# A change to a kernel

A Trainium2 kernel in Tile. Each change is traced through the code before it is run; then its result is given, and at the end why.

## The inputs

From the reference program:

~~~python
kernel_name = 'mk_adaln_ffn_d1_seqx_r2_e0f863'
~~~

The reference program's inputs, by name, type and shape:

~~~text
x: float32 [16, 512, 512]
itok_B_0_2: int32 [16]
L0_cond_W1: float32 [512, 128]
L0_cond_b1: float32 [128]
L0_cond_v: float32 [128]
L0_ffn_ln_gamma: float32 [512]
L0_ffn_ln_beta: float32 [512]
L0_ffn_fc1_q: int32 [512, 2048]
L0_ffn_fc1_scales: float32 [4, 2048]
L0_ffn_fc1_bias: float32 [2048]
L0_ffn_fc2_q: int32 [2048, 512]
L0_ffn_fc2_scales: float32 [16, 512]
L0_ffn_fc2_bias: float32 [512]
~~~

## The kernel

This version passes the check below.

~~~python
from contextlib import ExitStack
import concourse.bass as bass
import concourse.tile as tile
from concourse import mybir
from concourse.masks import make_identity
from concourse._compat import with_exitstack
F32 = mybir.dt.float32
F32R = mybir.dt.float32r
I32 = mybir.dt.int32
AF = mybir.ActivationFunctionType
ALU = mybir.AluOpType
AX = mybir.AxisListType
PSUM = bass.MemoryType.PSUM
DRAM = bass.MemoryType.DRAM
BIG = 1.0e30
EPS = 1.0e-5
P = 128
LAG = 16
BURST = (30, 32)
SLOTS = {
    "t0": -4, "t1": 0, "t2": 4, "t3": 6,
    "xf0": -3, "xf1": 1, "xf2": 5, "xf3": 7,
    "xTh0": -2, "xTh1": 2, "xTh2": 6, "xTh3": 8,
    "xTl0": 0, "xTl1": 4, "xTl2": 7, "xTl3": 9,
    "cp0": 9, "cp1": 10, "cp2": 11, "cp3": 12,
    "th": 13, "sp": 14, "ms": 14, "sr": 15, "sa": 16, "pm": 16, "sm": 18, "sd": 18, "pen": 19, "m1": 20, "m2": 22, "cc": 23, "mx": 24, "sc": 26, "dg": 28,
    "xh0": 19, "xh1": 24, "xh2": 27, "xh3": 30,
    "xl0": 19, "xl1": 24, "xl2": 27, "xl3": 30,
    "exp": 29, "e1": 31, "zp": 33, "zf": 34, "zs": 34, "dh": 33, "dl": 36, "cs": 35, "cl": 38, "vf": 39, "vs": 40, "zq": 40, "zc": 41, "rr": 41,
    "vp0": 35, "vp1": 36, "vp2": 37, "vp3": 38,
    "up0": 42, "up1": 44, "up2": 46, "up3": 48,
    "u0": 43, "u1": 45, "u2": 47, "u3": 49,
    "bn0": 44, "bn1": 46, "bn2": 48, "bn3": 50,
    "kk": 51, "k2": 53,
    "hn0": 53, "hn1": 53, "hn2": 54, "hn3": 54,
    "ht0": 56, "ht1": 58, "ht2": 62, "ht3": 66,
    "hf0": 57, "hf1": 59, "hf2": 63, "hf3": 67,
    "hh0": 58, "hh1": 61, "hh2": 64, "hh3": 68,
    "hl0": 60, "hl1": 64, "hl2": 66, "hl3": 69,
    "xb0": 66, "xb1": 67, "xb2": 70, "xb3": 71,
    "rs0": 70, "rs1": 72, "rs2": 74, "rs3": 76,
}
@with_exitstack
def pooled_ffn_kernel(ctx, tc, x, itok, w1c, b1c, vc, gamma, beta, q1, s1, b1, q2, s2, b2, out):
    nc = tc.nc
    NB, S, D = x.shape
    A = w1c.shape[1]
    F = q1.shape[1]
    NC = S // P
    ND = D // P
    NF = F // P
    assert A == P and S == 512 and D == 512
    const = ctx.enter_context(tc.tile_pool(name="const", bufs=1))
    wpool = ctx.enter_context(tc.tile_pool(name="weights", bufs=1))
    sb = ctx.enter_context(tc.tile_pool(name="work", bufs=1))
    ps = ctx.enter_context(tc.tile_pool(name="psum", bufs=1, space=PSUM))
    dr = ctx.enter_context(tc.tile_pool(name="scratch", bufs=1, space=DRAM))
    V = nc.vector
    G = nc.gpsimd
    AC = nc.scalar
    PE = nc.tensor
    def tmp(name, n=512, dt=F32):
        return sb.tile([P, n], dt, tag="tmp", bufs=6, name=name)
    def misc(name):
        return ps.tile([P, 512], F32, tag="misc", bufs=1, name=name)
    xt = {}
    def load_x(b):
        xt[b] = [sb.tile([P, D], F32, tag="x", bufs=12, name=f"x_{b}_{c}") for c in range(NC)]
        for c in range(NC):
            nc.sync.dma_start(out=xt[b][c], in_=x[b, c * P:(c + 1) * P, :])
    load_x(0)
    ident = const.tile([P, P], F32, name="ident")
    make_identity(nc, ident)
    NR1 = ND * NF
    rows = tmp("rows")[:, 0:P]
    r0 = {}
    at = 0
    for name, ap, n in (("gamma", gamma, ND), ("beta", beta, ND), ("b1", b1, NF), ("b1c", b1c, 1), ("v", vc, 1)):
        nc.scalar.dma_start(out=rows[at:at + n, :], in_=ap.rearrange("(r p) -> r p", p=P))
        r0[name] = at
        at += n
    nc.scalar.dma_start(out=rows[at:at + NR1, :], in_=s1.rearrange("g (c p) -> (g c) p", p=P))
    r0["s1"] = at
    at += NR1
    tp = misc("tp")
    PE.transpose(tp[:, 0:at], rows[0:at, :], ident[0:at, 0:at])
    cols = const.tile([P, at], F32, name="cols")
    V.tensor_copy(cols, tp[:, 0:at])
    def col(name, i=0, n=1):
        return cols[:, r0[name] + i:r0[name] + i + n]
    rat1 = const.tile([P, (ND - 1) * NF], F32, name="rat1")
    V.reciprocal(rat1, col("s1", NF, (ND - 1) * NF))
    V.tensor_tensor(rat1, rat1, col("s1", 0, (ND - 1) * NF), ALU.mult)
    w1cf = [tmp(f"w1cf{g}") for g in range(1)]
    w1f = w1cf[0]
    nc.scalar.dma_start(out=w1f.rearrange("p (k a) -> p k a", k=ND), in_=w1c.rearrange("(k p) a -> p k a", p=P))
    wch = const.tile([P, ND * A], F32R, name="wch")
    wcl = const.tile([P, ND * A], F32R, name="wcl")
    V.tensor_copy(wch, w1f)
    V.tensor_tensor(wcl, w1f, wch.bitcast(F32), ALU.subtract)
    vrep = const.tile([P, P], F32, name="vrep")
    V.tensor_scalar(vrep, ident, 0.0, col("v"), ALU.mult, ALU.add)
    onesf = const.tile([P, 2], F32, name="onesf")
    G.memset(onesf, 1.0)
    ones = const.tile([P, 2], F32R, name="ones")
    V.tensor_copy(ones, onesf)
    K = const.tile([P, P], F32, name="K")
    K2 = const.tile([P, P], F32, name="K2")
    G.iota(K, pattern=[[-1, P]], base=0, channel_multiplier=1, allow_small_or_imprecise_dtypes=True)
    V.tensor_scalar(K2, K, 0.0, None, ALU.is_lt)
    V.tensor_scalar(K, K, 0.0, None, ALU.is_gt)
    V.tensor_tensor(K, K, K2, ALU.subtract)
    V.tensor_tensor(K2, K, K, ALU.mult)
    pf = const.tile([P, 8], F32, name="pf")
    G.iota(pf[:, 0:1], pattern=[[0, 1]], base=0, channel_multiplier=1, allow_small_or_imprecise_dtypes=True)
    V.tensor_scalar(pf[:, 1:2], pf[:, 0:1], 32.0, None, ALU.is_ge)
    for t in (64.0, 96.0):
        V.tensor_scalar(pf[:, 2:3], pf[:, 0:1], t, None, ALU.is_ge)
        V.tensor_tensor(pf[:, 1:2], pf[:, 1:2], pf[:, 2:3], ALU.add)
    V.scalar_tensor_tensor(pf[:, 3:4], pf[:, 1:2], -32.0, pf[:, 0:1], ALU.mult, ALU.add)
    j4 = const.tile([P, NC], F32, name="j4")
    G.iota(j4, pattern=[[1, NC]], base=0, channel_multiplier=0, allow_small_or_imprecise_dtypes=True)
    sel = const.tile([P, NC], F32, name="sel")
    V.tensor_scalar(sel, j4, pf[:, 3:4], None, ALU.is_equal)
    Lm = const.tile([P, NC], F32, name="Lm")
    Um = const.tile([P, NC], F32, name="Um")
    Rm = const.tile([P, NC], F32, name="Rm")
    V.tensor_scalar(Lm, j4, pf[:, 3:4], None, ALU.is_gt)
    V.tensor_scalar(Um, j4, pf[:, 3:4], None, ALU.is_lt)
    V.tensor_scalar(pf[:, 4:5], pf[:, 3:4], float(NC), None, ALU.is_lt)
    V.tensor_scalar(Um, Um, pf[:, 4:5], None, ALU.mult)
    V.tensor_tensor(Rm, Lm, Um, ALU.add)
    V.tensor_scalar(Rm, Rm, -BIG, BIG, ALU.mult, ALU.add)
    iti = const.tile([P, NB], I32, name="iti")
    nc.scalar.dma_start(out=iti, in_=itok.rearrange("(o n) -> o n", o=1).to_broadcast((P, NB)))
    gt = const.tile([P, NB], F32, name="gt")
    V.tensor_copy(gt, iti)
    is0 = const.tile([P, NB], F32, name="is0")
    is1 = const.tile([P, NB], F32, name="is1")
    isc = const.tile([P, NB], F32, name="isc")
    V.tensor_scalar(is0, gt, 0.0, None, ALU.is_equal)
    V.tensor_scalar(is1, gt, 1.0, None, ALU.is_equal)
    V.tensor_tensor(isc, is0, is1, ALU.add)
    al = const.tile([P, NB], F32, name="al")
    be = const.tile([P, NB], F32, name="be")
    kd = const.tile([P, NB], F32, name="kd")
    V.tensor_copy(kd, isc)
    V.tensor_scalar(isc, isc, -1.0, 1.0, ALU.mult, ALU.add)
    V.scalar_tensor_tensor(al, kd, 0.5, isc, ALU.mult, ALU.subtract)
    V.tensor_tensor(be, is0, is1, ALU.subtract)
    nL = const.tile([P, NB], F32, name="nL")
    nU = const.tile([P, NB], F32, name="nU")
    nD = const.tile([P, NB], F32, name="nD")
    kL = const.tile([P, NB], F32, name="kL")
    kU = const.tile([P, NB], F32, name="kU")
    V.tensor_scalar(nL, is1, -BIG, None, ALU.mult)
    V.tensor_scalar(nU, is0, -BIG, None, ALU.mult)
    V.tensor_scalar(nD, isc, -BIG, None, ALU.mult)
    V.tensor_scalar(kL, is1, -1.0, 1.0, ALU.mult, ALU.add)
    V.tensor_scalar(kU, is0, -1.0, 1.0, ALU.mult, ALU.add)
    V.tensor_scalar(al, al, BIG, None, ALU.mult)
    V.tensor_scalar(be, be, 0.5 * BIG, None, ALU.mult)
    V.tensor_scalar(isc, isc, BIG, None, ALU.mult)
    jn = const.tile([P, NC], F32, name="jn")
    G.iota(jn, pattern=[[P, NC]], base=0, channel_multiplier=1, allow_small_or_imprecise_dtypes=True)
    jr = const.tile([P, NC], F32, name="jr")
    V.tensor_scalar(jr, jn, -1.0, float(S - 1), ALU.mult, ALU.add)
    cnt = const.tile([P, NB * NC], F32, name="cnt")
    penc = const.tile([P, NB * NC], F32, name="penc")
    scr = const.tile([P, NB * NC], F32, name="scr")
    bc = lambda t: t.rearrange("p (b o) -> p b o", o=1).to_broadcast((P, NB, NC))
    cb = lambda t: t.rearrange("p (o c) -> p o c", o=1).to_broadcast((P, NB, NC))
    v3 = lambda t: t.rearrange("p (b c) -> p b c", c=NC)
    V.tensor_tensor(v3(cnt), cb(jn), bc(kL), ALU.mult)
    V.tensor_tensor(v3(scr), cb(jr), bc(kU), ALU.mult)
    V.tensor_tensor(cnt, cnt, scr, ALU.add)
    V.tensor_tensor(v3(cnt), v3(cnt), bc(kd), ALU.add)
    V.tensor_tensor(v3(penc), cb(Lm), bc(nL), ALU.mult)
    V.tensor_tensor(v3(scr), cb(Um), bc(nU), ALU.mult)
    V.tensor_tensor(penc, penc, scr, ALU.add)
    V.tensor_tensor(v3(penc), v3(penc), cb(Rm), ALU.subtract)
    b2h = const.tile([P, D], F32, name="b2h")
    nc.scalar.dma_start(out=b2h, in_=b2.rearrange("(o n) -> o n", o=1).to_broadcast((P, D)))
    G.tensor_scalar(b2h, b2h, 0.5, 0.0, ALU.mult, ALU.add)
    mhalf = const.tile([P, NC], F32, name="mhalf")
    G.memset(mhalf, -0.5)
    e1 = const.tile([P, NC * P], F32R, name="e1")
    G.memset(e1.bitcast(F32), 0.0)
    rho = wpool.tile([P, NF, D], F32, name="rho")
    Q1 = [[wpool.tile([P, 512], F32R, name=f"q1_{g}_{n}") for n in range(F // 512)] for g in range(ND)]
    Q2 = [wpool.tile([P, D], F32R, name=f"q2_{f}") for f in range(NF)]
    hh, hl = {}, {}
    def prep(b, slots, misc, H):
        X = xt[b]
        T = {}
        todo = []
        when = {}
        def op(name, deps, fn):
            at = max([slots[name]] + [when[d] for d in deps])
            when[name] = at
            todo.append((at, len(todo), name, fn))
        c4 = lambda ap: ap.rearrange("p (c l) -> p c l", c=NC)
        blk = lambda ap, c: ap[:, c * P:(c + 1) * P]
        def high(dst, src, eng=None):
            eng = eng or H
            if eng is G:
                G.tensor_scalar(dst, src, 1.0, 0.0, ALU.mult, ALU.add)
            elif eng is V:
                V.tensor_copy(dst, src)
            else:
                AC.copy(dst, src)
        def low(dst, src, hi, eng=V):
            eng.tensor_tensor(dst, src, hi.bitcast(F32), ALU.subtract)
        def ftile(name, dt=F32R):
            T[name] = sb.tile([P, D], dt, tag="xs", bufs=8, name=f"{name}_{b}")
            return T[name]
        def t2(name, n=512):
            T[name] = tmp(f"{name}_{b}", n)
            return T[name]
        def small(name, n, dt=F32):
            T[name] = sb.tile([P, n], dt, tag=name, bufs=2, name=f"{name}_{b}")
            return T[name]
        def bank(name):
            T[name] = misc(f"{name}_{b}")
            return T[name]
        for d in range(ND):
            def f(d=d):
                t = bank(f"t{d}")
                for c in range(NC):
                    PE.transpose(blk(t, c), blk(X[c], d), ident)
            op(f"t{d}", (), f)
            op(f"xf{d}", (f"t{d}",), lambda d=d: AC.copy(t2(f"xf{d}"), T[f"t{d}"]))
            op(f"xTh{d}", (f"xf{d}",), lambda d=d: high(ftile(f"xTh{d}"), T[f"xf{d}"]))
            op(f"xTl{d}", (f"xTh{d}",), lambda d=d: low(ftile(f"xTl{d}"), T[f"xf{d}"], T[f"xTh{d}"]))
        for d in range(ND):
            def f(d=d):
                cp = T["cp"] if d else bank("cp")
                PE.matmul(cp, blk(wch, d), T[f"xTh{d}"], start=d == 0, stop=False)
                PE.matmul(cp, blk(wcl, d), T[f"xTh{d}"], start=False, stop=False)
                PE.matmul(cp, blk(wch, d), T[f"xTl{d}"], start=False, stop=d == ND - 1)
            op(f"cp{d}", (f"xTl{d}",) + ((f"cp{d - 1}",) if d else ()), f)
        op("th", ("cp3",), lambda: AC.activation(t2("th"), T["cp"], AF.Tanh, bias=col("b1c")))
        op("sp", ("th",), lambda: PE.matmul(bank("sp"), vrep, T["th"], start=True, stop=True))
        def f():
            G.memset(t2("pm", 513)[:, 0:1], -BIG)
            G.memset(t2("sm", 513)[:, 512:513], -BIG)
        op("ms", ("sp",), f)
        op("sr", ("sp",), lambda: AC.copy(t2("sr"), T["sp"]))
        op("sa", ("sr",), lambda: AC.activation(t2("sa"), T["sp"], AF.Identity, bias=nD[:, b:b + 1]))
        op("pm", ("sr", "ms"), lambda: V.tensor_tensor_scan(T["pm"][:, 1:513], T["sr"], T["sr"], -BIG, ALU.max, ALU.max))
        op("sm", ("sr", "ms"), lambda: V.tensor_tensor_scan(T["sm"][:, 0:512][:, ::-1], T["sr"][:, ::-1], T["sr"][:, ::-1], -BIG, ALU.max, ALU.max))
        op("sd", ("sr",), lambda: G.affine_select(c4(t2("sd")), c4(T["sr"]), pattern=[[0, NC], [-1, P]], compare_op=ALU.is_equal, fill=0.0, base=0, channel_multiplier=1))
        def f():
            pen = sb.tile([P, P], F32, tag="pen", bufs=1, name=f"pen_{b}")
            T["pen"] = pen
            V.tensor_scalar(pen, K2, al[:, b:b + 1], isc[:, b:b + 1], ALU.mult, ALU.add)
            V.scalar_tensor_tensor(pen, K, be[:, b:b + 1], pen, ALU.mult, ALU.add)
        op("pen", (), f)
        op("m1", ("pm", "sa"), lambda: V.scalar_tensor_tensor(T["sa"], T["pm"][:, 0:512], nL[:, b:b + 1], T["sa"], ALU.add, ALU.max))
        op("m2", ("sm", "m1"), lambda: V.scalar_tensor_tensor(T["sa"], T["sm"][:, 1:513], nU[:, b:b + 1], T["sa"], ALU.add, ALU.max))
        op("cc", ("m2",), lambda: G.tensor_tensor(c4(t2("cc")), c4(T["sa"]), penc[:, b * NC:(b + 1) * NC].rearrange("p (c o) -> p c o", o=1).to_broadcast((P, NC, P)), ALU.subtract))
        op("dg", ("m2", "pen"), lambda: V.tensor_tensor(c4(t2("dg")), c4(T["sa"]), T["pen"].rearrange("p (o l) -> p o l", o=1).to_broadcast((P, NC, P)), ALU.add))
        def f():
            mx = small("mx", 24)
            V.tensor_reduce(mx[:, 4:8], c4(T["sr"]), AX.X, ALU.max)
            V.tensor_tensor(mx[:, 16:20], mx[:, 4:8], sel, ALU.mult)
            V.tensor_reduce(mx[:, 20:21], mx[:, 16:20], AX.X, ALU.add)
        op("mx", ("sr",), f)
        def f():
            mx = T["mx"]
            V.tensor_reduce(mx[:, 0:4], c4(T["sd"]), AX.X, ALU.add)
            V.tensor_tensor(mx[:, 8:12], mx[:, 0:4], mx[:, 4:8], ALU.subtract)
        op("sc", ("sd", "mx"), f)
        for c in range(NC):
            op(f"xh{c}", (f"cp{c}",), lambda c=c: high(ftile(f"xh{c}"), X[c]))
            op(f"xl{c}", (f"xh{c}",), lambda c=c: low(ftile(f"xl{c}"), X[c], T[f"xh{c}"], G))
        def f():
            mx, cc, dg = T["mx"], T["cc"], T["dg"]
            AC.activation(mx[:, 12:16], mx[:, 8:12], AF.Exp)
            AC.activation(cc, cc, AF.Exp, bias=mx[:, 20:21], scale=-1.0)
            for c in range(NC):
                AC.activation(blk(dg, c), blk(dg, c), AF.Exp, bias=mx[:, c:c + 1], scale=-1.0)
        op("exp", ("sc", "cc", "dg"), f)
        e13 = lambda r: e1[:, r * 32:r * 32 + 3 * (P + 1) + 1:P + 1]
        def f():
            ex = T["mx"][:, 12:16]
            for r in range(3):
                V.tensor_copy(e13(r), ex)
            V.tensor_tensor(e13(3), ex, e13(0).bitcast(F32), ALU.subtract)
        op("e1", ("exp",), f)
        def f():
            zp = bank("zp")
            for c in range(NC):
                PE.matmul(zp[:, 0:2], blk(e1, c), ones, start=c == 0, stop=c == NC - 1)
        op("zp", ("e1",), f)
        op("zf", ("zp",), lambda: AC.copy(small("zf", 2), T["zp"][:, 0:2]))
        def f():
            zs, zf = small("zs", 2, F32R), T["zf"]
            V.tensor_copy(zs, zf)
            low(zs[64:96, :], zf[64:96, :], zs[64:96, :])
        op("zs", ("zf",), f)
        def one(name, dt=F32R):
            T[name] = sb.tile([P, S], dt, tag=name, bufs=1, name=f"{name}_{b}")
            return T[name]
        op("dh", ("exp",), lambda: high(one("dh"), T["dg"]))
        op("dl", ("dh",), lambda: low(one("dl"), T["dg"], T["dh"]))
        op("cs", ("exp",), lambda: high(one("cs"), T["cc"]))
        op("cl", ("cs",), lambda: low(T["cs"][32:64, :], T["cc"][32:64, :], T["cs"][32:64, :]))
        for c in range(NC):
            def f(c=c):
                vp = T["vp"] if c else bank("vp")
                PE.matmul(vp, blk(e1, c), T[f"xh{c}"], start=c == 0, stop=False)
                PE.matmul(vp, blk(e1, c), T[f"xl{c}"], start=False, stop=c == NC - 1)
            op(f"vp{c}", ("e1", f"xl{c}") + ((f"vp{c - 1}",) if c else ()), f)
        op("vf", ("vp3",), lambda: AC.copy(t2("vf"), T["vp"]))
        def f():
            vs, vf = one("vs"), T["vf"]
            high(vs, vf, V)
            low(vs[64:96, :], vf[64:96, :], vs[64:96, :])
        op("vs", ("vf",), f)
        def f():
            zq = bank("zq")
            for c in range(NC):
                z2 = zq[:, 2 * c:2 * c + 2]
                PE.matmul(z2, blk(T["dh"], c), ones, start=True, stop=False)
                PE.matmul(z2, blk(T["dl"], c), ones, start=False, stop=False)
                PE.matmul(z2, blk(T["cs"], c), T["zs"], start=False, stop=True)
        op("zq", ("dl", "cl", "zs"), f)
        op("zc", ("zq",), lambda: AC.copy(small("zc", 8), T["zq"][:, 0:8]))
        def f():
            sm4 = small("sm4", 12)
            V.tensor_tensor(sm4[:, 0:4], T["zc"][:, 0:8:2], cnt[:, b * NC:(b + 1) * NC], ALU.mult)
            V.reciprocal(sm4[:, 0:4], sm4[:, 0:4])
        op("rr", ("zc",), f)
        for c in range(NC):
            def f(c=c):
                up = bank(f"up{c}")
                PE.matmul(up, blk(T["dh"], c), T[f"xh{c}"], start=True, stop=False)
                PE.matmul(up, blk(T["dl"], c), T[f"xh{c}"], start=False, stop=False)
                PE.matmul(up, blk(T["dh"], c), T[f"xl{c}"], start=False, stop=False)
                PE.matmul(up, blk(T["cs"], c), T["vs"], start=False, stop=True)
            op(f"up{c}", ("dl", "cl", "vs", f"xl{c}"), f)
            op(f"u{c}", (f"up{c}",), lambda c=c: AC.copy(t2(f"u{c}"), T[f"up{c}"]))
            def f(c=c):
                mv = T["mv"] if c else small("mv", 2 * NC)
                bs = sb.tile([P, 6], F32, tag="bs", bufs=2, name=f"bs_{b}_{c}")
                V.bn_stats(bs, T[f"u{c}"])
                V.bn_aggr(mv[:, 2 * c:2 * c + 2], bs)
            op(f"bn{c}", (f"u{c}",) + ((f"bn{c - 1}",) if c else ()), f)
        def f():
            sm4 = T["sm4"]
            rr, r2, kk = sm4[:, 0:4], sm4[:, 4:8], sm4[:, 8:12]
            V.tensor_tensor(r2, rr, rr, ALU.mult)
            V.tensor_tensor(r2, r2, T["mv"][:, 1:8:2], ALU.mult)
            V.tensor_scalar(r2, r2, EPS, None, ALU.add)
            G.tensor_tensor(kk, r2, mhalf, ALU.pow)
        op("kk", ("rr", "bn3"), f)
        op("k2", ("kk",), lambda: V.tensor_tensor(T["sm4"][:, 8:12], T["sm4"][:, 8:12], T["sm4"][:, 0:4], ALU.mult))
        for c in range(NC):
            op(f"hn{c}", ("k2",), lambda c=c: V.tensor_scalar(ftile(f"hn{c}", F32), T[f"u{c}"], T["mv"][:, 2 * c:2 * c + 1], T["sm4"][:, 8 + c:9 + c], ALU.subtract, ALU.mult))
        hh[b], hl[b] = [None] * ND, [None] * ND
        for d in range(ND):
            def f(d=d):
                t = bank(f"ht{d}")
                for c in range(NC):
                    PE.transpose(blk(t, c), blk(T[f"hn{c}"], d), ident)
            op(f"ht{d}", ("hn0", "hn1", "hn2", "hn3"), f)
            op(f"hf{d}", (f"ht{d}",), lambda d=d: AC.activation(t2(f"hf{d}"), T[f"ht{d}"], AF.Identity, scale=col("gamma", d)))
            def f(d=d):
                hh[b][d] = sb.tile([P, S], F32R, tag="hh", bufs=5, name=f"hh_{b}_{d}")
                high(hh[b][d], T[f"hf{d}"])
            op(f"hh{d}", (f"hf{d}",), f)
            def f(d=d):
                hl[b][d] = sb.tile([P, S], F32R, tag="hl", bufs=5, name=f"hl_{b}_{d}")
                low(hl[b][d], T[f"hf{d}"], hh[b][d])
            op(f"hl{d}", (f"hh{d}",), f)
        for c in range(NC):
            op(f"xb{c}", (f"xl{c}",), lambda c=c: G.tensor_tensor(X[c], X[c], b2h, ALU.add))
            op(f"rs{c}", (f"xb{c}", f"u{c}", "rr"), lambda c=c: V.scalar_tensor_tensor(X[c], T[f"u{c}"], T["sm4"][:, c:c + 1], X[c], ALU.mult, ALU.add))
        return sorted(todo, key=lambda o: o[:2])
    ybank = {}
    yhl = {}
    zbank = {}
    def fc1_slot(t):
        g = (-t) % 4
        Fi = (t - 3 * g) // 4
        if Fi < 0 or Fi >= NB * NF:
            return
        b, f = divmod(Fi, NF)
        if g == 0:
            ybank[Fi] = ps.tile([P, S], F32, tag="y", bufs=3, name=f"yp_{Fi}")
        yp = ybank[Fi]
        w = Q1[g][f // 4][:, (f % 4) * P:(f % 4 + 1) * P]
        PE.matmul(yp, w, hh[b][g], start=g == 0, stop=False, skip_group_check=g > 0)
        PE.matmul(yp, w, hl[b][g], start=False, stop=True, skip_group_check=g > 0)
        if g < ND - 1:
            i = g * NF + f
            if BURST[0] <= t % 64 < BURST[1]:
                V.tensor_scalar(yp, yp, rat1[:, i:i + 1], None, ALU.mult)
            else:
                AC.activation(yp, yp, AF.Identity, scale=rat1[:, i:i + 1])
        else:
            y = sb.tile([P, S], F32, tag="yf", bufs=2, name=f"yf_{Fi}")
            yh = sb.tile([P, S], F32R, tag="yh", bufs=3, name=f"yh_{Fi}")
            yl = sb.tile([P, S], F32R, tag="yl", bufs=3, name=f"yl_{Fi}")
            AC.activation(y, yp, AF.Silu, scale=col("s1", (ND - 1) * NF + f), bias=bias1[:, f:f + 1])
            G.tensor_scalar(yh, y, 1.0, 0.0, ALU.mult, ALU.add)
            G.tensor_tensor(yl, y, yh.bitcast(F32), ALU.subtract)
            yhl[Fi] = (yh, yl)
            del ybank[Fi]
    def fc2_slot(t):
        Fi, tt = divmod(t - LAG, 4)
        if Fi < 0 or Fi >= NB * NF:
            return
        b, f = divmod(Fi, NF)
        if f == 0 and tt % 2 == 0:
            zbank[tt // 2] = ps.tile([P, 2, D], F32, tag=f"z{tt // 2}", bufs=1, name=f"z_{Fi}_{tt}")
        z = zbank[tt // 2]
        yh, yl = yhl[Fi]
        w = slice(tt * P, (tt + 1) * P)
        PE.matmul(z[:, tt % 2, :], yh[:, w], Q2[f], start=f == 0, stop=False, skip_group_check=f > 0)
        PE.matmul(z[:, tt % 2, :], yl[:, w], Q2[f], start=False, stop=True, skip_group_check=f > 0)
        if tt % 2:
            if f < NF - 1:
                V.tensor_tensor(z, z, rho[:, f:f + 1, :].to_broadcast((P, 2, D)), ALU.mult)
            else:
                for i in range(2):
                    c = tt - 1 + i
                    zt = tmp(f"zt_{b}_{c}")
                    V.tensor_tensor(zt, z[:, i, :], rho[:, NF - 1, :], ALU.mult)
                    (G if i else V).tensor_tensor(xt[b][c], xt[b][c], zt, ALU.add)
                    nc.sync.dma_start(out=out[b, c * P:(c + 1) * P, :], in_=xt[b][c])
    def step(gen, until):
        if gen[0] is None:
            return
        while gen[1] <= until:
            try:
                gen[1] = next(gen[0])
            except StopIteration:
                gen[0] = None
                return
    NPN = 512 // P
    NN = F // 512
    bh = const.tile([P, 2 * ND], F32R, name="bh")
    bh2 = bh.rearrange("p (g t) -> p g t", t=2)
    V.tensor_copy(bh2[:, :, 0], col("beta", 0, ND))
    V.tensor_tensor(bh2[:, :, 1], col("beta", 0, ND), bh2[:, :, 0].bitcast(F32), ALU.subtract)
    bias1 = const.tile([P, NF], F32, name="bias1")
    stage = {}
    def load_weights(n):
        for key, src in [((1, g, n), q1[g * P:(g + 1) * P, n * 512:(n + 1) * 512]) for g in range(ND)] + \
                [((2, f), q2[f * P:(f + 1) * P, :]) for f in range(n * NPN, (n + 1) * NPN)]:
            stage[key] = sb.tile([P, 512], I32, tag="x", bufs=12, name="st")
            nc.sync.dma_start(out=stage[key], in_=src)
    def convert(eng, *key):
        dst = Q1[key[1]][key[2]] if key[0] == 1 else Q2[key[1]]
        if eng is V:
            V.tensor_scalar(dst, stage[key], -128.0, None, ALU.add)
        else:
            G.tensor_scalar(dst, stage[key], 1.0, -128.0, ALU.mult, ALU.add)
    def beta_products(n, bank):
        bp = bank(f"bp{n}")
        for f in range(NPN):
            for g in range(ND):
                i = f * ND + g
                PE.matmul(bp[:, 2 * i:2 * i + 2], Q1[g][n][:, f * P:(f + 1) * P], bh[:, 2 * g:2 * g + 2], start=True, stop=True)
        return bp
    def beta_bias(n, bp):
        lo, hi = n * NPN, (n + 1) * NPN
        bq = sb.tile([P, NPN * ND], F32, tag="bq", bufs=1, name="bq")
        V.tensor_reduce(bq, bp[:, 0:2 * NPN * ND].rearrange("p (i t) -> p i t", t=2), AX.X, ALU.add)
        b3 = bq.rearrange("p (f g) -> p f g", g=ND)
        V.tensor_tensor(b3, b3, col("s1", 0, ND * NF).rearrange("p (g f) -> p f g", g=ND)[:, lo:hi, :], ALU.mult)
        V.tensor_reduce(bias1[:, lo:hi], b3, AX.X, ALU.add)
        V.tensor_tensor(bias1[:, lo:hi], bias1[:, lo:hi], col("b1", lo, NPN), ALU.add)
    W = NF * D // P
    flat = s2.rearrange("g (q w) -> (g q) w", w=W)
    sn = const.tile([P, W], F32, name="sn")
    sd = const.tile([P, W], F32, name="sd")
    G.memset(sd, 2.0)
    nc.scalar.dma_start(out=sn, in_=flat)
    nc.scalar.dma_start(out=sd[0:P - P // NF, :], in_=flat[P // NF:P, :])
    ra = sb.tile([P, D], F32, tag="hl", bufs=5, name="ra")
    rh = sb.tile([P, D], F32R, tag="vs", bufs=1, name="rh")
    rl = sb.tile([P, D], F32R, tag="hh", bufs=5, name="rl")
    G.memset(ra, 0.0)
    idr = const.tile([P, NF], F32R, name="idr")
    V.tensor_copy(idr, ident[:, 0:NF])
    V.reciprocal(sd, sd)
    V.tensor_tensor(sn, sn, sd, ALU.mult)
    nc.scalar.dma_start(out=ra[0:NF, :], in_=sn)
    def ratios():
        V.tensor_copy(rh, ra)
        V.tensor_tensor(rl, ra, rh.bitcast(F32), ALU.subtract)
    def spread(f):
        t = ps.tile([P, 2, D], F32, tag=f"z{f // 2 % 2}", bufs=1, name=f"rho{f}")
        for i in range(2):
            one = idr[:, f + i:f + i + 1].to_broadcast((P, P))
            PE.matmul(t[:, i, :], one, rh, start=True, stop=False)
            PE.matmul(t[:, i, :], one, rl, start=False, stop=True)
        AC.copy(rho[:, f:f + 2, :], t)
    turn = [0]
    def anybank(name):
        turn[0] += 1
        tag, n = (("misc", 1), ("y", 3), ("y", 3), ("y", 3))[turn[0] % 4]
        return ps.tile([P, 512], F32, tag=tag, bufs=n, name=name)
    queue = []
    def later(at, fn):
        queue.append((at, len(queue), fn))
    with tc.manual_schedule():
        load_weights(0)
        if NB > 1:
            load_x(1)
        for n in range(1, NN):
            load_weights(n)
        for g in range(ND):
            convert(G, 1, g, 0)
        hooks = {
            "xTl3": [ratios] + [lambda f=f: convert(V, 2, f) for f in range(NPN)] + [lambda g=g: convert(V, 1, g, 1) for g in range(ND)] + [lambda f=f: convert(V, 2, f) for f in range(NPN, 2 * NPN)],
            "cp3": [lambda: bps.append(beta_products(0, anybank)), lambda: spread(0), lambda: spread(2)],
            "sa": [lambda f=f: spread(f) for f in range(4, NF, 2)],
            "dg": [lambda: beta_bias(0, bps[0])],
        }
        bps = []
        for _, k, name, fn in prep(0, dict.fromkeys(SLOTS, 0), anybank, AC):
            if name[:2] in ("xb", "rs"):
                later(SLOTS[name] - 64, fn)
            else:
                fn()
                for h in hooks.get(name, ()):
                    h()
        for n in range(1, NN):
            at = (3, 18, 30)[n - 1]
            if n > 1:
                for i in range(ND):
                    later(at - 12 + 2 * i, lambda i=i, n=n: convert((V, G)[i % 2], 1, i, n))
                    later(at - 4 + 2 * i, lambda i=i, n=n: convert((V, G)[i % 2], 2, n * NPN + i))
            later(at, lambda n=n: bps.append(beta_products(n, misc)))
            later(at + 1, lambda n=n: beta_bias(n, bps[n]))
        first = min(SLOTS.values())
        for t in range(first, NB * 64 + LAG):
            i = t % 64
            if i == LAG + 10 and t // 64 + 2 < NB:
                load_x(t // 64 + 2)
            nb, r = divmod(t - first, 64)
            if r == 0:
                if nb + 1 < NB:
                    for at, k, _, fn in prep(nb + 1, SLOTS, misc, G):
                        later(at + nb * 64, fn)
                queue.sort(key=lambda o: o[0])
            fc1_slot(t)
            fc2_slot(t)
            while queue and queue[0][0] <= t:
                queue.pop(0)[2]()
_INS = ['x', 'itok_B_0_2', 'L0_cond_W1', 'L0_cond_b1', 'L0_cond_v', 'L0_ffn_ln_gamma', 'L0_ffn_ln_beta', 'L0_ffn_fc1_q', 'L0_ffn_fc1_scales', 'L0_ffn_fc1_bias', 'L0_ffn_fc2_q', 'L0_ffn_fc2_scales', 'L0_ffn_fc2_bias']
def build(arrays):
    import concourse.bacc as _bacc
    nc = _bacc.Bacc("TRN2", target_bir_lowering=False, num_devices=1)
    args = []
    for name in _INS:
        a = arrays[f"in_{name}_dram"]
        args.append(nc.dram_tensor(f"in_{name}_dram", a.shape, mybir.dt.from_np(a.dtype), kind="ExternalInput").ap())
    args.append(nc.dram_tensor("out_0_dram", arrays["in_x_dram"].shape, F32, kind="ExternalOutput").ap())
    with tile.TileContext(nc) as tc:
        pooled_ffn_kernel(tc, *args)
    return nc
def kernel(**inputs):
    import numpy as _np
    from concourse.bass_utils import run_bass_kernel_spmd as _run
    arrays = {f"in_{name}_dram": _np.ascontiguousarray(inputs[name]) for name in _INS}
    nc = build(arrays)
    r = _run(nc, [arrays], core_ids=[0])
    return r.results[0]["out_0_dram"]
~~~

## The check

Each version is built for the chip and then run in the instruction-level simulator with its race detector on. The run must end, and the outputs must be finite and agree with the reference within bounds. A version can fail by a data race, a semaphore race, a deadlock, NaN or inf, wrong values, a read of memory that it has not written, or a refusal by the build. The simulator fills memory that was never written with NaN and refuses most reads of bytes that still belong to an earlier tile. Tile gives a tile its slot at its first write; tiles of one tag take their slots in the order in which the code first writes them, while other ready work may be reordered; a deadlock over slots is found when the kernel is built.

## Change 1, to the kernel above

~~~diff
--- before.py
+++ after.py
@@ -212,7 +212,8 @@
         def low(dst, src, hi, eng=V):
             eng.tensor_tensor(dst, src, hi.bitcast(F32), ALU.subtract)
         def ftile(name, dt=F32R):
-            T[name] = sb.tile([P, D], dt, tag="xs", bufs=8, name=f"{name}_{b}")
+            tag, n = ("hh" if name[1] == "h" else "hl", 5) if b == 0 and name[0] == "x" and name[1] != "T" else ("xs", 8)
+            T[name] = sb.tile([P, D], dt, tag=tag, bufs=n, name=f"{name}_{b}")
             return T[name]
         def t2(name, n=512):
             T[name] = tmp(f"{name}_{b}", n)
@@ -258,7 +259,7 @@
         op("pen", (), f)
         op("m1", ("pm", "sa"), lambda: V.scalar_tensor_tensor(T["sa"], T["pm"][:, 0:512], nL[:, b:b + 1], T["sa"], ALU.add, ALU.max))
         op("m2", ("sm", "m1"), lambda: V.scalar_tensor_tensor(T["sa"], T["sm"][:, 1:513], nU[:, b:b + 1], T["sa"], ALU.add, ALU.max))
-        op("cc", ("m2",), lambda: G.tensor_tensor(c4(t2("cc")), c4(T["sa"]), penc[:, b * NC:(b + 1) * NC].rearrange("p (c o) -> p c o", o=1).to_broadcast((P, NC, P)), ALU.subtract))
+        op("cc", ("m2",), lambda: (V if b == 0 else G).tensor_tensor(c4(t2("cc")), c4(T["sa"]), penc[:, b * NC:(b + 1) * NC].rearrange("p (c o) -> p c o", o=1).to_broadcast((P, NC, P)), ALU.subtract))
         op("dg", ("m2", "pen"), lambda: V.tensor_tensor(c4(t2("dg")), c4(T["sa"]), T["pen"].rearrange("p (o l) -> p o l", o=1).to_broadcast((P, NC, P)), ALU.add))
         def f():
             mx = small("mx", 24)
@@ -272,7 +273,7 @@
             V.tensor_tensor(mx[:, 8:12], mx[:, 0:4], mx[:, 4:8], ALU.subtract)
         op("sc", ("sd", "mx"), f)
         for c in range(NC):
-            op(f"xh{c}", (f"cp{c}",), lambda c=c: high(ftile(f"xh{c}"), X[c]))
+            op(f"xh{c}", (f"cp{c}",) if b else (), lambda c=c: high(ftile(f"xh{c}"), X[c]))
             op(f"xl{c}", (f"xh{c}",), lambda c=c: low(ftile(f"xl{c}"), X[c], T[f"xh{c}"], G))
         def f():
             mx, cc, dg = T["mx"], T["cc"], T["dg"]
@@ -368,7 +369,7 @@
             op(f"hf{d}", (f"ht{d}",), lambda d=d: AC.activation(t2(f"hf{d}"), T[f"ht{d}"], AF.Identity, scale=col("gamma", d)))
             def f(d=d):
                 hh[b][d] = sb.tile([P, S], F32R, tag="hh", bufs=5, name=f"hh_{b}_{d}")
-                high(hh[b][d], T[f"hf{d}"])
+                high(hh[b][d], T[f"hf{d}"], G)
             op(f"hh{d}", (f"hf{d}",), f)
             def f(d=d):
                 hl[b][d] = sb.tile([P, S], F32R, tag="hl", bufs=5, name=f"hl_{b}_{d}")
@@ -517,12 +518,14 @@
             convert(G, 1, g, 0)
         hooks = {
             "xTl3": [ratios] + [lambda f=f: convert(V, 2, f) for f in range(NPN)] + [lambda g=g: convert(V, 1, g, 1) for g in range(ND)] + [lambda f=f: convert(V, 2, f) for f in range(NPN, 2 * NPN)],
-            "cp3": [lambda: bps.append(beta_products(0, anybank)), lambda: spread(0), lambda: spread(2)],
-            "sa": [lambda f=f: spread(f) for f in range(4, NF, 2)],
+            "cp3": [lambda: bps.append(beta_products(0, anybank))],
+            "sa": [lambda f=f: spread(f) for f in range(0, 8, 2)],
+            "vf": [lambda f=f: spread(f) for f in range(8, 12, 2)],
+            "u3": [lambda f=f: spread(f) for f in range(12, 16, 2)],
             "dg": [lambda: beta_bias(0, bps[0])],
         }
         bps = []
-        for _, k, name, fn in prep(0, dict.fromkeys(SLOTS, 0), anybank, AC):
+        for _, k, name, fn in prep(0, dict(SLOTS, **{f"x{h}{c}": 8 for h in "hl" for c in range(NC)}), anybank, AC):
             if name[:2] in ("xb", "rs"):
                 later(SLOTS[name] - 64, fn)
             else:
~~~

### Trace

1. The hunks in diff order.
 - `ftile`: for b == 0, `xh*` moves to tag "hh" and `xl*` to "hl" (5 buffers each). `xTh/xTl` and `hn` stay in "xs".
 - `cc`: for b == 0 it runs on VectorE.
 - `xh{c}`: no dependency on `cp{c}` when b == 0.
 - `hh{d}`: the rounding copy is on `G` for every sample.
 - Hooks: `spread(0..6)` after "sa", `spread(8,10)` after "vf", `spread(12,14)` after "u3".
 - `prep(0, ...)` now gets SLOTS with all xh/xl at 8, so sample 0 is emitted in slot order.

2. Emission order for sample 0, from `sorted(todo, key=lambda o: o[:2])`.
 - t0 at -4, xf0 at -3, and so on. xh0..xh3 and xl0..xl3 are at 8 because their deps are empty or xh. xTl3 and cp0 are at 9, cp3 at 12.
 - After that: sa 16, dg 28, exp 29, e1 31, vp3 38, vf 39, vs 40, zq 40, up0 42, u0 43, up3 48, u3 49, hn 53, ht0 56.
 - Does any consumer come before its producer? `op` takes the maximum of its own slot and those of its deps, and ties fall back to creation order, so no.

3. Tag "hh", five slots.
 - First writes: xh0..xh3 at slot 8, then `rl` in `ratios` (hook of xTl3, slot 9). That makes five, with no wait.
 - hh_0_0 at 58 needs a release. xh0's last readers are vp0 and up0, emitted before. The four hh tiles take the four xh slots.
 - `rl` is read last by `spread(14)` after u3, before slot 58. This tag holds.

4. Tag "hl", five slots.
 - `ra` is written first by the memset, then xl0..xl3 at slot 8, also five.
 - hl_0_0 at 60 takes a slot freed by `ra` (last read in `ratios`) or by an xl (last read in vp/up; `xb` only depends on it). No overrun.

5. Operands.
 - `cc` on `V` subtracts two fp32 SBUF operands, one of them a broadcast view; the neighbouring `dg` has the same form on `V`.
 - `high(hh, hf, G)` is `G.tensor_scalar(dst, src, 1.0, 0.0, ...)` from a tmp tile in SBUF. The Trainium skill's ban on GPSIMD touching PSUM is not met, because `hf` was already copied out of `ht`.
 - xh reads `X[c]`, which the load DMA wrote. Legal.

6. PSUM banks through `anybank`: turns 1, 2, 3 give "y", turn 4 gives "misc".
 - t0, t1, t2 use y; t3 misc; cp (turn 5), bp0 (6) and sp (7) use y; zp (8) misc; vp (9), zq (10), up0 (11) y; up1 (12) misc; up2, up3 y.
 - Is a y slot missing at turn 9? cp is freed by `th` (13), bp0 by `beta_bias` after dg (28), and vp starts at 35. Closed by the position of `th`.
 - z0 and z1 alternate among spreads, each freed by `AC.copy(rho...)`. The first fc2 tile comes only in the later main loop.

7. Tag "tmp", six slots.
 - Sample 0 now follows the order that later samples used, without the interleaved `zt` tiles. `sr`, `pm`, `sm`, `sa`, `sd` and `th` are six at slot 18; `th` goes after `sp`.
 - `cc` at 23 can take the freed `pm` or `sm`, whose last reads are m1 (20) and m2 (22). `dg` at 28 follows with `sd` freed by `sc` (26). Nothing waits on a later instruction.

8. Tag "vs", one buffer, is next, since spreads moved.
 - `rh = sb.tile([P, D], F32R, tag="vs", bufs=1, name="rh")`, written in `ratios`.
 - Read by `PE.matmul(t[:, i, :], one, rh, start=True, stop=False)` in every `spread`.
 - The op "vs" calls `one("vs")`, which is `sb.tile([P, S], F32R, tag=name, bufs=1, ...)`: the same pool, same tag, one slot.
 - `vs` can be written only after all accessors of `rh` have finished. The old code emitted every spread by the "sa" hook, far ahead of `vs`.

9. Where are the last readers of `rh` now?
 - spread(0..6) come after sa (16) and spread(8,10) after vf (39), all before vs (40).
 - spread(12) and spread(14) come after u3 (49), nine slots after `vs` needs the buffer.

10. The waits, engine by engine.
 - VectorE: `high(vs, vf, V)` waits for the release of `rh`, hence for the matmuls of spread(12) and spread(14).
 - TensorE in code order: zq, up0, up1, up2, up3, then spread(12), spread(14). up0 contains `PE.matmul(up, blk(T["cs"], c), T["vs"], ...)`, which waits for `vs`.
 - The skill's TensorE page lets only LDWEIGHTS be pulled ahead and keeps MATMULs in program order, so spread(12) cannot pass up0 on that queue.
 - The cycle is vs → rh release → spread(14) → up0 → vs.

11. Could the scheduler issue spread(12) before up0?
 - Its data (`rh`, `rl`, `idr`, a free z0) does not depend on `vs`, so free reordering of ready work would break the cycle.
 - However, all of this lies inside `with tc.manual_schedule():`, and the kernel places instructions by hand slots there. Its implementation is not printed. Its name and use indicate that each engine keeps code order.
 - The passing code does have slot waits on later code: `load_x(1)` waits for `convert(G, 1, g, 0)`. That one crosses from SP to GPSIMD with no return path, so per-engine order suffices there. The new wait does have a return path, on TensorE.

12. The remaining places.
 - `e1`, `zs`, `mx` and `sm4` keep their tags.
 - xb/rs of sample 0 still go to the queue at 66-64 and later, after u0..u3 and rr exist.
 - `bias1` is complete for n = 0 at dg. `rho` pairs 12 and 14 are emitted before the main loop. No second fault appears.

13. Weighing.
 - The single finding is the one-buffer tag "vs": `vs` needs `rh`'s slot while two spreads that still read `rh` stand behind up0..up3, which need `vs`. Under per-engine code order this is certain and found while building.
 - The doubt is whether the scheduler would hoist the ready spreads. The forecast is a deadlock over that slot.

Verdict before the run: it deadlocks (chance of passing: 17 in 100).

### Result

The version deadlocked.

~~~text
DeadlockException: Deadlock detected!
Tile st_289 (needed by I-290, InstDMACopy from kernel.py::455) is waiting for a slot of tag 'x' of pool 'work' (bufs=12); all of that tag's slots are held by st_281, st_283, st_285, st_287, x_0_0_69, x_0_1_70, x_0_2_71, x_0_3_72, x_1_0_257, x_1_1_258, x_1_2_259, x_1_3_260.
Tile vs_0_531 (needed by I-532, InstTensorCopy from kernel.py::209) is waiting for a slot of tag 'vs' of pool 'work' (bufs=1); all of that tag's slots are held by rh_231.
If the tiles on a line above must be live at the same time, raise bufs= for their tag or give some of them another tag.
  line 574, in kernel: nc = build(arrays)
  line 567, in build: with tile.TileContext(nc) as tc:
~~~

## Trying a fix

Steps 8 to 10 found this fault: vs_0_531 waits for rh_231, the only holder of tag 'vs', behind the two `u3` spreads. Line st_289 follows from it: its release comes in the later main loop. All readers of `rh` must precede op `vs`; hook `vf` is the last such hook.

~~~diff
--- before.py
+++ after.py
@@ -521,6 +521,5 @@
             "cp3": [lambda: bps.append(beta_products(0, anybank))],
             "sa": [lambda f=f: spread(f) for f in range(0, 8, 2)],
-            "vf": [lambda f=f: spread(f) for f in range(8, 12, 2)],
-            "u3": [lambda f=f: spread(f) for f in range(12, 16, 2)],
+            "vf": [lambda f=f: spread(f) for f in range(8, 16, 2)],
             "dg": [lambda: beta_bias(0, bps[0])],
         }
~~~

All eight spreads now stand before `vs` and `up0` in code order, so `rh` is released without a wait on later TensorE work. The `z0` and `z1` tiles still alternate, each freed by its ScalarE copy. The counts for `hh` and `hl` stay at five, and `tmp` stays within six. The remaining risk is a second slot or simulator fault that the build's deadlock hid; the recount shows none, so a pass is likely. Chance of passing: 90 in 100.

The patched version passed the check.

The pass confirms that emitting the last two spreads before `vs` breaks the cycle; the patched version was not run on a chip. "All readers of `rh` must precede op `vs`" is too strong: what the cycle requires is that they precede `up0` on TensorE. The patch cures the fault for the check and gives up the later place of `spread(12)` and `spread(14)` behind `u3`; the rest of the change stays.

## Why change 1 failed

The rule that decides the case: a tile of a one-buffer tag waits for every reader of the tile before it, so where each engine keeps code order, as inside `manual_schedule`, none of those readers may stand on its engine behind an instruction that needs the new tile. It comes from `bufs=1` in both the `rh` line and `one("vs")`, with the TensorE leg read from the code. Before the change, sample 0 was emitted in creation order and the "cp3" and "sa" hooks issued all spreads ahead of `vs`, which protected the shared tag.

On a chip. The build stops while the instructions are being ordered, so no program exists and nothing reaches a chip.

The trace in hindsight. The forecast was right, by the real cause. Steps 8 to 10 decided it, and they hold. Step 11 rested on a guess about the unprinted `manual_schedule`; the deadlock is consistent with code order per engine, and the ready spreads were not hoisted past up0. The trace did not foresee the stalled "x" tag, which needed no second fault: the patched version passed with that tag untouched. Step 12's other checks are consistent with that pass, since the patched version changes only where two spreads are emitted.

To carry over. When a change emits readers of a tile later, look up every other tile of its tag: with one buffer, and where each engine keeps code order as inside `manual_schedule`, no reader may stand behind an instruction on its own engine that waits, directly or through others, for the next tile.
